# A change to a kernel

A Trainium2 kernel in raw Bass for eight cores. Each change is traced through the code before it is run; then its result is given, and at the end why.

## The inputs

The reference program's inputs, by name, type and shape, before any split over the cores:

~~~text
L0_attn_hidden_states: float32 [1, 2048, 128]
L0_attn_Wq: float32 [128, 128]
L0_attn_bq: float32 [128]
L0_attn_Wk: float32 [128, 128]
L0_attn_bk: float32 [128]
L0_attn_Wv: float32 [128, 128]
L0_attn_bv: float32 [128]
L0_attn_Wo: float32 [128, 128]
L0_attn_bo: float32 [128]
L0_attn_rel_W: float32 [3, 256]
L0_attn_rel_b: float32 [3]
L0_attn_logical_bias: float32 [16, 3]
L0_attn_gate_W: float32 [16, 128]
L0_attn_gate_b: float32 [16]
L0_ffn_Wr1: float32 [128, 64]
L0_ffn_br1: float32 [64]
L0_ffn_ln_scale: float32 [64]
L0_ffn_ln_bias: float32 [64]
L0_ffn_Wr2: float32 [64, 8]
L0_ffn_br2: float32 [8]
L0_ffn_W1: float32 [8, 128, 1024]
L0_ffn_b1: float32 [8, 1024]
L0_ffn_W2: float32 [8, 512, 128]
L0_ffn_b2: float32 [8, 128]
~~~

## The kernel

This version passes the check below. Parts that the changes do not touch are left out, as marked.

~~~python
from contextlib import ExitStack
import concourse.bass as bass
from concourse import mybir
F32 = mybir.dt.float32
F16 = mybir.dt.float16
I32 = mybir.dt.int32
ALU = mybir.AluOpType
ACT = mybir.ActivationFunctionType
AX_X = mybir.AxisListType.X
P = 128
NCORES = 8
S, D = 2048, 128
H, HD = 16, 8
T = S // P
OWN = S // NCORES
QT = OWN // P
NS = 512
FC = S // NS
CT = NS // P
GROUPS, SIDES, GH = 4, 2, 2
SIDE = P // SIDES
PIECE = GH * HD
LOW_QUERIES, SHIFT_ROW, LOW_KEYS = PIECE, 2 * PIECE, 3 * PIECE
SHIFT_UNIT = 32.0
UQ = P // GH
UNITS = OWN // UQ
STEPS = UNITS * T
PAIRS = GROUPS * FC
# ... lines 29 to 34 stand in the diff
JC = CW // P
CAP = 2.0 ** 62
VG, VH = 4, 2
VP = H // VH
VW = VH * HD + 1
E, F = 8, 512
FT = F // P
R1 = 64
# ... lines 43 to 50 left out
LATER = [("wvT", D), ("woT", GH * D), ("bv", VP * HD), ("bo", D), ("diag", IB), ("wr1", R1), ("br1", R1), ("lns", R1), ("lnb", R1),
         ("wr2", E), ("br2", E), ("b2", D), ("before", E * E), ("b1", E * 2 * FT)]
AT, n = {}, 0
for _name, _w in FIRST + LATER:
    AT[_name] = slice(n, n + _w)
# ... lines 56 to 59 left out
def build(nc, x, consts, w1, w2, out):
    a_dram = nc.dram_tensor("a_parts", [2, OWN, 4, H], F16, kind="Internal").ap()
    p_dram = nc.dram_tensor("p_parts", [QT * HALVES, P, 4, CW], F16, kind="Internal").ap()
    ctx = ExitStack()
    with ctx:
        def sb(name, shape, dt, c=ctx):
            return c.enter_context(nc.sbuf_tensor(name, shape, dt))
        def sem(name, c=ctx):
            return c.enter_context(nc.semaphore(name))
# ... lines 69 to 83 left out
        layer(nc, sb, sem, locals())
# ... lines 85 to 103 left out
def variance_and_bits(nc, dve, done, eps, g, t):
    variance_with_eps(nc, done, eps, g, slice(t, t + 1))
# ... lines 106 to 112 left out
def improve_root(nc, dve, done, g, t):
    for i in range(ROOT_TURNS):
        newton_root(nc, dve, done, g, slice(t, t + 1), 3 * i)
# ... lines 116 to 127 left out
def layer(nc, sb, sem, g):
# ... lines 129 to 131 left out
    p_dram, a_dram, w1, w2, out = g["p_dram"], g["a_dram"], g["w1"], g["w2"], g["out"]
    with ExitStack() as ctx:
# ... lines 134 to 142 left out
        qum = sb("qum", [P, GROUPS, OWN], F16, ctx)
        qud = sb("qud", [P, GROUPS, OWN], F16, ctx)
        qb = sb("qb", [P, UNITS, GROUPS, GH, UQ], F16, ctx)
# ... lines 146 to 152 left out
        turn = sb("turn", [P, QT, 4], F32, ctx)
        gates = sb("gates", [P, QT * H + UNITS * HPS], F32, ctx)
        gate = gates[:, 0:QT * H].rearrange("p (t h) -> p t h", t=QT)
# ... lines 156 to 158 left out
        gparts = sb("gparts", [P, 2, QT, 2, 2, H], F16, ctx)
        ast = sb("ast", [P, QT * BLOCKS, H], F16, ctx)
        diag = sb("diag", [P, IB], F16, ctx)
        acur = sb("acur", [P, QT, BLOCKS * H, IB], F16, ctx)
        ex = sb("ex", [P, QT, 2, 2, NS], F32, ctx)
        prob = sb("prob", [P, QT, HALVES, 2, CW], F32, ctx)
# ... lines 165 to 167 left out
        stacks = {(0, 0): pst[:, 0], (0, 1): pst[:, 1], (1, 0): pst2, (1, 1): pst[:, 0]}
# ... lines 169 to 184 left out
        lgt = sb("lgt", [P, QT, E], F32, ctx)
        pairs = sb("pairs", [P, E, E], F32, ctx)
        same = sb("same", [P, E, E], F32, ctx)
        chosen = sb("chosen", [P, QT, E], F32, ctx)
        row = sb("row", [P, QT], F32, ctx)
        apart = sb("apart", [P, QT, E], F32, ctx)
        wts = sb("wts", [P, QT, E], F32, ctx)
        down_wts = sb("down_wts", [P, QT, E], F32, ctx)
        wtT = sb("wtT", [E, QT, P], F32, ctx)
        b1s = sb("b1s", [P, E, 2 * FT], F32, ctx)
        G = sb("G", [P, PACE, P], F32, ctx)
        hid = sb("hid", [P, 2, FT, P], F32, ctx)
        w1p = prob[:, :, :, :, :].rearrange("p t c r k -> p (t c r k)").bitcast(F16).rearrange(
            "p (e a n) -> p e a n", e=E, a=2)
# ... lines 199 to 205 stand in the diff
                 "w1_in0", "w1_in1", "w2_in", "w_sc", "w_hi", "w_lo", "b1_sc", "xn2", "xt2_ps", "xt2", "x_hi", "x_lo", "h_ps",
                 "gelu_exp", "hT_ps", "hT", "l_ps", "sig", "wd", "wT_ps", "wT", "b2_ps", "b2_in", "x2ps", "x1ps", "gl", "hd",
                 "yps", "acc", "out"]
        s = {name: sem("a_" + name, ctx) for name in names}
        for c in range(FC):
            s[f"x{c}"] = sem(f"a_x{c}", ctx)
        for half in range(HALVES):
            s[f"k_in{half}"] = sem(f"a_k_in{half}", ctx)
            for w in range(P // UQ):
                s[f"st_in{half}{w}"] = sem(f"a_st_in{half}{w}", ctx)
        for w in range(P // UQ):
            s[f"p_out{w}"] = sem(f"a_p_out{w}", ctx)
        for t in range(QT):
            for name in ("ag", "rs", "h", "hrs", "hg", "r", "w"):
                s[f"{name}{t}"] = sem(f"e_{name}{t}", ctx)
# ... lines 221 to 226 stand in the diff
        OWN_QUERIES = (1, 2)
        NATURAL = 3
        BUSY_BANKS = (7, 3)
        ROUTE = (6, 7)
        X2_BANKS, X1_BANKS = (0, 2, 4), (1, 3, 5)
        SUM_BANK = 6
        HIDDEN = QT * E * FT
# ... lines 234 to 236 left out
        def cols(c):
            return slice(c * NS, (c + 1) * NS)
        def unit(n):
            return divmod(n, P // UQ)
        def relation_sums(t, c):
            half, at = divmod(c, FC // HALVES)
            return prob[:, t, half, :, at * NS:(at + 1) * NS]
        def hidden(n):
            rest, ft = divmod(n, FT)
            t, e = divmod(rest, E)
            return t, e, ft, rest
        def half_of(t, c):
            return t * HALVES + c
        def parts_of(t, c):
            return pp[:, half_of(t, c) % 2].rearrange("p (r n) k -> p r n k", n=2)
        with nc.Block() as block:
            @block.sync
            def _(sp):
                xv = x_view(g["x"])
                for c in range(FC):
                    sp.dma_start(xs[:, CT * c:CT * (c + 1), :], xv[:, CT * c:CT * (c + 1), :]).then_inc(s[f"x{c}"], 16)
                sp.dma_start(cst[:, N_FIRST:], g["consts"][:, N_FIRST:]).then_inc(s["later"], 16)
                def stack_keys(half):
                    sp.wait_ge(s["kl"], 2 * (half + 1))
                    here = slice(half * CW, (half + 1) * CW)
                    for first, part in ((0, kh), (LOW_QUERIES, kh), (LOW_KEYS, kl)):
                        for v in range(SIDES):
                            sp.dma_start(kst[v * SIDE + first:v * SIDE + first + PIECE, :, here],
                                         part[v * SIDE:(v + 1) * SIDE, here]).then_inc(s[f"k_in{half}"], 16)
                def stack_probabilities(t, c):
                    k = half_of(t, c)
                    sp.wait_ge(s["hi"], 2 * (k + 1))
                    sp.wait_ge(s["lo"], 2 * (k + 1))
                    if (t, c) == (0, 1):
                        for half in range(HALVES):
                            sp.wait_ge(s[f"k_in{half}"], K_INS)
                    if (t, c) == (1, 0):
                        sp.wait_ge(s["sum0"], FC)
                        sp.wait_ge(s["sum1"], FC)
                    if (t, c) == (1, 1):
                        sp.wait_ge(s["scores"], T + JC)
                    for w in range(P // UQ):
                        mine = slice(w * UQ, (w + 1) * UQ)
# ... lines 280 to 292 stand in the diff
                for z in range(2):
                    sp.dma_start(a_dram[z].rearrange("(t p) a h -> p t (a h)", p=P),
# ... lines 295 to 305 stand in the diff
                    elif e == 1:
                        sp.wait_ge(s["kc"], FC)
                        sp.wait_ge(s["v_ps"], FC)
# ... lines 309 to 324 stand in the diff
                for t in range(QT):
                    sp.wait_ge(s["acc"], E * (t + 1))
                    sp.dma_start(out[t * P:(t + 1) * P, :], xs[:, t, :]).then_inc(s["out"], 16)
                sp.wait_ge(s["out"], 16 * QT)
            @block.gpsimd
            def _(pool):
                nc.gpsimd.memset(ones[:, :], 1.0).then_inc(s["w_small"], 1)
# ... lines 332 to 335 left out
                pool.wait_ge(s["first"], 16)
                nc.gpsimd.tensor_tensor(wnat[:, 0:2], C("relI")[:, 0:2], C("relI")[:, 2:3].to_broadcast([P, 2]),
                                        ALU.subtract).then_inc(s["w_nat"], 1)
                nc.gpsimd.tensor_copy(wnat[:, 2:], C("gateT")).then_inc(s["w_nat"], 1)
                nc.gpsimd.tensor_tensor(drb[:, :], C("relb")[:, 0:2], C("relb")[:, 2:3].to_broadcast([P, 2]),
                                        ALU.subtract).then_inc(s["w_nat"], 1)
# ... lines 342 to 348 left out
                for r in range(3):
                    nc.gpsimd.tensor_scalar(dJb[:, r, :], ones[:, :], dJ[:, r:r + 1], 1.0, ALU.mult,
                                            ALU.mult).then_inc(s["w_rel"], 1)
                nc.gpsimd.tensor_scalar(wqs[:, :, :].rearrange("p g n -> p (g n)"), C("wqS"), QSCALE, 1.0,
                                        ALU.mult, ALU.mult).then_inc(s["w_q"], 1)
                nc.gpsimd.tensor_scalar(bqs[:, :], C("bqS"), QSCALE, 1.0, ALU.mult, ALU.mult).then_inc(s["w_q"], 1)
                nc.gpsimd.tensor_copy(zm[:, :], C("zmask")).then_inc(s["w_q"], 1)
# ... lines 356 to 361 stand in the diff
                    t, w = unit(n)
                    blocks = slice(n * UB, (n + 1) * UB)
                    rows = slice(w * UB * H, (w + 1) * UB * H)
                    nc.gpsimd.tensor_tensor(
                        acur[:, t, rows, :],
                        ast[:, blocks, :].rearrange("p b (h a) -> p (b h) a", a=1).to_broadcast([P, UB * H, IB]),
                        diag[:, :].rearrange("p (a i) -> p a i", a=1).to_broadcast([P, UB * H, IB]),
# ... lines 369 to 376 left out
                def lows(t, c, first=0, classes=2):
                    end = first + classes
                    pool.wait_ge(s["hi"], 2 * half_of(t, c) + end)
                    a = parts_of(t, c)
                    nc.gpsimd.tensor_tensor(a[:, first:end, 1, :], prob[:, t, c, first:end, :], a[:, first:end, 0, :],
                                            ALU.subtract).then_inc(s["lo"], classes)
                def highs(t, c):
                    for w in range(P // UQ):
                        pool.wait_ge(s[f"p_out{w}"], 16 * (c + 1))
                    for r in range(2):
                        pool.wait_ge(s["prob"], 2 * half_of(t, c) + r + 1)
                        nc.gpsimd.tensor_copy(parts_of(t, c)[:, r, 0, :], prob[:, t, c, r, :]).then_inc(s["hi"], 1)
                def queries(n):
                    full = [P, GROUPS, GH, UQ]
                    mine = qud[:, :, n * UQ:(n + 1) * UQ]
                    nc.gpsimd.tensor_tensor(qb[:, n], mine.rearrange("p g (a i) -> p g a i", a=1).to_broadcast(full),
                                            zm[:, :].rearrange("p (a z b) -> p a z b", a=1, b=1).to_broadcast(full),
                                            ALU.mult).then_inc(s["qb"], 1)
                pool.wait_ge(s["qud"], GROUPS)
# ... lines 396 to 399 left out
                for c in range(FC // HALVES, FC):
                    sums(0, c)
                pool.wait_ge(s["a_in"], 16 * 2 * SIDES)
# ... lines 403 to 411 left out
                    queries(n)
                    diagonal(n)
                nc.gpsimd.tensor_tensor(xs[:, 0:QT, :], xs[:, 0:QT, :],
                                        C("bo").rearrange("p (a d) -> p a d", a=1).to_broadcast([P, QT, D]),
                                        ALU.add).then_inc(s["bo"], 1)
                b1 = C("b1").rearrange("p (e n) -> p e n", e=E)
                nc.gpsimd.tensor_copy(b1s[:, :, FT:], b1[:, :, FT:]).then_inc(s["b1_sc"], 1)
# ... lines 419 to 425 stand in the diff
                    pool.wait_ge(s["w_hi"], e + 1)
# ... lines 427 to 442 stand in the diff
            @block.scalar
            def _(act):
                act.dma_start(cst[:, 0:N_FIRST], g["consts"][:, 0:N_FIRST]).then_inc(s["first"], 16)
                act.preload_act_table_set("natural_log_exp_and_others")
                def root(c):
                    rough_root(nc, act, s["rs"], g, slice(CT * c, CT * (c + 1)), ROOT_STEPS * c)
                def tokens(c):
# ... lines 450 to 454 left out
                def high_queries():
                    act.wait_ge(s["w_q"], 4)
                    for gr in range(GROUPS):
                        act.wait_ge(s["q_ps"], gr // 2 * 2 + 2)
                        nc.scalar.activation(qum[:, gr, :], banks[OWN_QUERIES[gr // 2]][:, gr % 2 * OWN:(gr % 2 + 1) * OWN],
                                             ACT.Identity, bias=bqm[:, gr:gr + 1], scale=C("qmask")).then_inc(s["qum"], 1)
                def relation_exps(c, t):
                    act.wait_ge(s["turn"], 3)
                    if c >= 2:
                        act.wait_ge(s[f"sum{t}"], c - 1)
                    for e in range(4):
# ... lines 466 to 468 left out
                        nc.scalar.activation(to, banks[row % 4], ACT.Exp, bias=turn[:, t, e:e + 1],
                                             scale=1.0 if e == 2 else -1.0).then_inc(s["ex"], 1)
                def logarithm(t, c, r):
                    act.wait_ge(s[f"sum{t}"], (c + 1) * FC // HALVES)
                    a = prob[:, t, c, r, :]
                    nc.scalar.activation(a, a, ACT.Ln, bias=1.0).then_inc(s["ln"], 1)
                def probability(t, c, r):
                    act.wait_ge(s["ln"], 2 * half_of(t, c) + r + 1)
                    a = prob[:, t, c, r, :]
                    nc.scalar.activation(a, a, ACT.Exp, scale=-1.0).then_inc(s["prob"], 1)
# ... lines 479 to 482 left out
                def highs(c, r):
                    act.wait_ge(s["prob"], 2 * half_of(0, c) + r + 1)
                    nc.scalar.copy(parts_of(0, c)[:, r, 0, :], prob[:, 0, c, r, :]).then_inc(s["hi"], 1)
# ... lines 486 to 499 left out
                act.wait_ge(s["nat"], 3)
                nc.scalar.activation(gates[:, :], gates[:, :], ACT.Exp, scale=-1.0).then_inc(s["gexp"], 1)
# ... lines 502 to 509 left out
                for r in range(2):
                    highs(0, r)
# ... lines 512 to 520 left out
                highs(1, 0)
                def shift_rows(n):
                    act.wait_ge(s["sh_ps"], n + 1)
                    act.wait_ge(s["qb"], n + 1)
                    row = SIDE + SHIFT_ROW
                    nc.scalar.copy(qb[row:row + GH, n].rearrange("p g z i -> p (g z i)"),
# ... lines 527 to 537 left out
                def copy_transposed(n):
# ... lines 539 to 542 left out
                    nc.scalar.copy(attT[:, :, w * UQ:(w + 1) * UQ],
# ... lines 544 to 562 left out
                    nc.scalar.activation(apart[:, t, :], apart[:, t, :], f, scale=scale).then_inc(s["sig"], 1)
                def gelu(n):
                    t, e, ft, _ = hidden(n)
                    act.wait_ge(s["x2ps"], n + 1)
                    if n == 0:
                        act.wait_ge(s["b1_sc"], 2)
                    if n >= PACE:
                        act.wait_ge(s["hd"], n - PACE + 1)
# ... lines 571 to 576 stand in the diff
                               ROUTE_AT["copy_hidden"]: (copy_hidden, 0), ROUTE_AT["sigmoid"]: (sigmoid, 0)})
                for k in range(STEPS):
                    n, j = divmod(k, T)
                    exps(k)
                    if n > 0 and j == 0:
                        copy_outputs(n - 1)
                    if n > 0 and j == OUT_TRANSPOSE_AT - 1:
# ... lines 584 to 598 left out
            @block.vector
            def _(dve):
                def statistics(c):
# ... lines 602 to 611 left out
                    return slice(CT * c, CT * (c + 1))
# ... lines 613 to 617 left out
                def root(c):
                    newton_root(nc, dve, s["rs"], g, slice(CT * c, CT * (c + 1)), ROOT_STEPS * c)
# ... lines 620 to 634 left out
                dve.wait_ge(s["nat_ps"], 1)
                dve.wait_ge(s["w_nat"], 3)
                nat = banks[NATURAL][:, 0:QT * (2 + H)].rearrange("p (t n) -> p t n", t=QT)
                nc.vector.tensor_tensor(alpha[:, :, :], nat[:, :, 0:2],
                                        drb[:, :].rearrange("p (a n) -> p a n", a=1).to_broadcast([P, QT, 2]),
                                        ALU.add).then_inc(s["nat"], 1)
                nc.vector.tensor_tensor(gate, nat[:, :, 2:],
                                        C("gateb").rearrange("p (a n) -> p a n", a=1).to_broadcast([P, QT, H]),
                                        ALU.add).then_inc(s["nat"], 1)
                nat2 = banks[NATURAL][:, P:P + UNITS * HPS].rearrange("p (n h) -> p n h", n=UNITS)
                nc.vector.tensor_tensor(gate2, nat2,
                                        C("gateb2").rearrange("p (a n) -> p a n", a=1).to_broadcast([P, UNITS, HPS]),
                                        ALU.add).then_inc(s["nat"], 1)
                dve.wait_ge(s["nat"], 1)
                nc.vector.tensor_scalar(turn[:, :, 0:2], alpha[:, :, :], -1.0, None, ALU.mult).then_inc(s["turn"], 1)
                nc.vector.tensor_tensor(turn[:, :, 2], alpha[:, :, 1], alpha[:, :, 0], ALU.subtract).then_inc(s["turn"], 1)
                nc.vector.tensor_tensor(turn[:, :, 3], alpha[:, :, 0], alpha[:, :, 1], ALU.subtract).then_inc(s["turn"], 1)
                for gr in range(GROUPS):
                    dve.wait_ge(s["qum"], gr // 2 * 2 + 2)
                    nc.vector.scalar_tensor_tensor(qud[:, gr, :], banks[OWN_QUERIES[gr // 2]][:, gr % 2 * OWN:(gr % 2 + 1) * OWN],
                                                   bqs[:, gr:gr + 1], qum[:, gr, :], ALU.add,
                                                   ALU.subtract).then_inc(s["qud"], 1)
                low_keys(1)
                dve.wait_ge(s["gexp"], 1)
                nc.vector.tensor_scalar(gates[:, :], gates[:, :], 1.0, None, ALU.add).then_inc(s["gate"], 1)
                dve.wait_ge(s["gate"], 1)
                nc.vector.reciprocal(gates[:, :], gates[:, :]).then_inc(s["gate"], 1)
                dve.wait_ge(s["w_small"], 4)
                nc.vector.scalar_tensor_tensor(dL[:, 2, :], dL[:, 0, :], 0.0, dL[:, 1, :], ALU.max, ALU.max).then_inc(s["gate"], 1)
                dve.wait_ge(s["gate"], 3)
                for r in range(2):
                    nc.vector.tensor_tensor(gated[:, :, r, :], gate, dL[:, r:r + 1, 0:H].to_broadcast([P, QT, H]),
                                            ALU.mult).then_inc(s["gate"], 1)
                nc.vector.scalar_tensor_tensor(gtop[:, :, :], gate2, 1.0 / SHIFT_UNIT,
                                               dL[:, 2:3, H:].to_broadcast([P, UNITS, HPS]), ALU.mult, ALU.mult).then_inc(s["gate"], 1)
                dve.wait_ge(s["gate"], 6)
                for t in range(QT):
                    twice = gated[:, t, :, :].rearrange("p r (a h) -> p r a h", a=1).to_broadcast([P, 2, 2, H])
                    nc.vector.tensor_copy(gparts[:, 0, t], twice).then_inc(s["gparts"], 1)
                for t in range(QT):
                    twice = gated[:, t, :, :].rearrange("p r (a h) -> p r a h", a=1).to_broadcast([P, 2, 2, H])
                    dve.wait_ge(s["gparts"], t + 1)
                    nc.vector.tensor_tensor(gparts[:, 1, t], twice, gparts[:, 0, t], ALU.subtract).then_inc(s["gparts"], 1)
                def sums(c):
                    dve.wait_ge(s["ex"], EXPS * c + 4)
                    a = relation_sums(0, c)
                    nc.vector.tensor_tensor(a, a, ex[:, 0, c % 2, :, :], ALU.add).then_inc(s["add0"], 1)
                    dve.wait_ge(s["add0"], c + 1)
                    nc.vector.tensor_scalar(a, a, CAP, None, ALU.min).then_inc(s["sum0"], 1)
                def cap_last():
# ... lines 685 to 694 stand in the diff
                        nc.vector.reduce_max(mx[:, m:m + 1], psM[:, m % 2, :], AX_X).then_inc(s["mxused"], 1)
                def two_maxima(n, p):
                    if p == 0:
                        dve.wait_ge(s["mrow"], n)
                    for i, v in enumerate((1, 0)):
                        m = SIDES * p + v
                        dve.wait_ge(s["mxs"], MAXS * n + SIDES * p + i + 1)
                        nc.vector.reduce_max(mx[:, m:m + 1], psM[:, v, :], AX_X).then_inc(s["mxused"], 1)
                def shift(n):
# ... lines 704 to 709 left out
                    for z in range(GH):
                        half = slice(z * UQ, (z + 1) * UQ)
                        nc.vector.scalar_tensor_tensor(
                            shpad[half, :, :].rearrange("p g (v r) -> p g v r", v=SIDES)[:, :, :, SHIFT_ROW + z],
                            mrow[half, :].rearrange("p (g v) -> p g v", v=SIDES), -1.0 / SHIFT_UNIT,
                            gtop[half, n, :].rearrange("p (g v) -> p g v", v=SIDES), ALU.mult,
                            ALU.subtract).then_inc(s["sh"], 1)
                def shift_rows(n):
                    dve.wait_ge(s["sh_ps"], n + 1)
                    dve.wait_ge(s["qb"], n + 1)
                    nc.vector.tensor_copy(qb[SHIFT_ROW:SHIFT_ROW + GH, n].rearrange("p g z i -> p (g z i)"),
                                          psX[SHIFT_ROW:SHIFT_ROW + GH, :]).then_inc(s["shrow"], 1)
                def normalize(n):
# ... lines 723 to 728 left out
                    for z in range(GH):
                        half = slice(z * UQ, (z + 1) * UQ)
                        nc.vector.tensor_tensor(att[half, :, :].rearrange("p (a r) d -> p a r d", a=VP // VG),
                                                v[half, :, :, z * HD:(z + 1) * HD],
                                                den[half, :, :].rearrange("p a (r b) -> p a r b", b=1)
                                                .to_broadcast([UQ, VP // VG, VG, HD]), ALU.mult).then_inc(s["att"], 1)
# ... lines 735 to 795 left out
                def rank(t):
# ... lines 797 to 800 left out
                    nc.vector.tensor_tensor(l, banks[ROUTE[t]][:, 3 * P:3 * P + E], C("br2"), ALU.add).then_inc(done, 1)
                    dve.wait_ge(done, 1)
                    mine = l.rearrange("p (e a) -> p e a", a=1).to_broadcast([P, E, E])
                    other = l.rearrange("p (a e) -> p a e", a=1).to_broadcast([P, E, E])
                    nc.vector.tensor_tensor(pairs[:, :, :], other, mine, ALU.is_gt).then_inc(done, 1)
                    nc.vector.tensor_tensor(same[:, :, :], other, mine, ALU.is_equal).then_inc(done, 1)
# ... lines 807 to 810 left out
                    nc.vector.tensor_tensor(flat(same), flat(same), C("before"), ALU.mult).then_inc(done, 1)
# ... lines 812 to 821 left out
                def compare(t):
# ... lines 823 to 826 left out
                    nc.vector.scalar_tensor_tensor(apart[:, t, :], l, 2.0, row[:, t:t + 1].to_broadcast([P, E]), ALU.mult,
# ... lines 828 to 841 left out
                def copy_weights(t):
                    dve.wait_ge(s["wT_ps"], t + 1)
                    nc.vector.tensor_copy(wtT[:, t, :], banks[ROUTE[t]][0:E, 0:P]).then_inc(s["wT"], 1)
# ... lines 845 to 858 left out
                def gather(to):
                    t, e = divmod(to, E)
# ... lines 861 to 870 left out
                low_keys(2)
                low_keys(3)
                maxima(0, 2)
                sums(1)
                maxima(2, CAP_AT)
                cap_last()
                maxima(CAP_AT, MAXS)
# ... lines 878 to 884 stand in the diff
                    if n + 1 < UNITS and j == SHIFT_AT:
                        shift(n + 1)
                    for of, p in PAIRS_AT[k]:
                        two_maxima(of, p)
                    if n + 1 < UNITS and j == SHIFT_AT:
                        shift_rows(n + 1)
                    if n > 0 and j == OUTPUTS_AT:
# ... lines 892 to 919 left out
                last = QT - 1
# ... lines 921 to 927 left out
                for n in range(HIDDEN):
# ... lines 929 to 932 left out
                    if n in beside:
                        beside[n](last)
                    if ft == FT - 2 and to > 0:
                        gather(to - 1)
                gather(QT * E - 1)
            @block.tensor
            def _(pe):
                pe.wait_ge(s["first"], 16)
# ... lines 941 to 950 left out
                def natural():
                    pe.wait_ge(s["w_nat"], 3)
# ... lines 953 to 955 left out
                    for n in range(UNITS):
                        for z in range(GH):
                            ins = nc.tensor.matmul(banks[NATURAL][z * UQ:(z + 1) * UQ, P + n * HPS:P + (n + 1) * HPS],
                                                   xT[:, n * UQ:(n + 1) * UQ],
                                                   wnat[:, 2 + H + z * HPS:2 + H + (z + 1) * HPS], start=True, stop=True)
                    ins.then_inc(s["nat_ps"], 1)
                def own_queries():
                    pe.wait_ge(s["w_q"], 4)
                    for gr in range(GROUPS):
                        nc.tensor.matmul(banks[OWN_QUERIES[gr // 2]][:, gr % 2 * OWN:(gr % 2 + 1) * OWN], wqs[:, gr, :],
                                         xT[:, 0:OWN], start=True, stop=True).then_inc(s["q_ps"], 1)
                def logits(c, r):
                    row = 3 * c + r
                    if row in OWN_QUERIES:
                        pe.wait_ge(s["qud"], 2 * OWN_QUERIES.index(row) + 2)
                    if row == NATURAL:
                        pe.wait_ge(s["nat"], 3)
# ... lines 973 to 985 left out
                def max_product(n, m, out):
                    c, gr, v = max_of(m)
                    side = slice(v * SIDE, (v + 1) * SIDE)
                    nc.tensor.matmul(out, qb[side, n, gr].rearrange("p z i -> p (z i)"), kst[side, gr, cols(c)],
                                     start=True, stop=True).then_inc(s["mxs"], 1)
                def maxima(lo, hi):
                    for m in range(lo, hi):
                        if m == 0:
                            pe.wait_ge(s["qb"], 1)
# ... lines 995 to 997 left out
                def one_maximum(n, p, v):
                    if p == 0:
                        pe.wait_ge(s["qb"], n + 1)
                    pe.wait_ge(s["mxused"], MAXS * n + (SIDES * p - v if p > 0 else 0))
                    max_product(n, SIDES * p + v, psM[:, v, :])
# ... lines 1003 to 1013 left out
                    for gr in range(GROUPS):
                        ins = nc.tensor.transpose(psX[:, gr * P:(gr + 1) * P], shpad[:, gr, :], C("ident"))
                    ins.then_inc(s["sh_ps"], 1)
                def score_bank(k, v):
                    return psS[:, k % 2, v * NS:(v + 1) * NS]
                def bias(k, block, v, own):
                    n, j = divmod(k, T)
# ... lines 1021 to 1027 stand in the diff
                                            start=own and block == 0, stop=not own and block == UB - 1,
                                            skip_group_check=True)
                def bias_waits(k):
                    n, j = divmod(k, T)
                    t, w = unit(n)
                    c, jj = divmod(j, JC)
                    if j == 0:
                        pe.wait_ge(s["acur"], n + 2)
                    if jj == 0:
                        pe.wait_ge(s[f"st_in{c}{w}"], ST_INS * (t + 1))
                    if k == 0:
                        pe.wait_ge(s["ex"], EXPS * FC)
                    if k >= 2:
                        pe.wait_ge(s["exps"], k - 1)
                def own_biases(k):
                    bias_waits(k)
                    for block in range(UB):
                        for v in range(SIDES):
                            bias(k, block, v, True)
                def other_biases(k):
                    pe.wait_ge(s["own"], SIDES * (k + 1))
                    for block in range(UB):
                        for v in range(SIDES):
                            ins = bias(k, block, v, False)
                    ins.then_inc(s["scores"], 1)
                def product(k, gr, v):
                    n, j = divmod(k, T)
                    side = slice(v * SIDE, (v + 1) * SIDE)
                    ins = nc.tensor.matmul(score_bank(k, v)[:, gr * P:(gr + 1) * P], kst[side, gr, j * P:(j + 1) * P],
                                           qb[side, n, gr].rearrange("p z i -> p (z i)"), start=False, stop=False,
# ... lines 1058 to 1060 left out
                def shift_ready(k):
                    n, j = divmod(k, T)
                    if j == 0:
                        pe.wait_ge(s["shrow"], SIDES * (n + 1))
                def products(k):
                    shift_ready(k)
                    for gr in range(GROUPS):
                        for v in range(SIDES):
                            product(k, gr, v)
                def scores_beside_maxima(k, n, p):
                    other_biases(k - 1)
                    one_maximum(n, p, 1)
                    bias_waits(k)
                    for block in range(UB):
                        bias(k, block, 0, True)
# ... lines 1076 to 1078 left out
                    for block in range(UB):
                        bias(k, block, 1, True)
                        if block % 2 == 0:
                            product(k, 2 + block // 2, 0)
# ... lines 1083 to 1085 left out
                def times_v(k):
# ... lines 1087 to 1090 left out
                    for a in range(VP // VG):
                        for r in range(VG):
                            at = a * VG + r
                            ins = nc.tensor.matmul(psO[32 * r:32 * r + VW, a * P:(a + 1) * P], V[:, j, at, :],
                                                   ET[:, k % 2, at * P:(at + 1) * P], start=j == 0 and a == 0,
# ... lines 1096 to 1125 left out
                def router_logits(t):
                    pe.wait_ge(s["hT"], t + 1)
                    nc.tensor.matmul(banks[ROUTE[t]][:, 3 * P:3 * P + E], hT[:, t, :], C("wr2")[0:R1, :],
                                     start=True, stop=True).then_inc(s["l_ps"], 1)
                def transpose_weights(t):
                    pe.wait_ge(s[f"w{t}"], 1)
                    nc.tensor.transpose(banks[ROUTE[t]][0:E, 0:P], wts[:, t, :], C("ident")).then_inc(s["wT_ps"], 1)
                def weighted_b2(t):
                    pe.wait_ge(s["wT"], t + 1)
                    nc.tensor.matmul(banks[ROUTE[t]][:, 2 * P:3 * P], wtT[:, t, :], C("b2")[0:E, :],
                                     start=True, stop=True).then_inc(s["b2_ps"], 1)
                def up(n):
# ... lines 1138 to 1146 left out
                    for half, done, used, bank in ((1, "x2ps", "gl", X2_BANKS[n % PACE]), (0, "x1ps", "hd", X1_BANKS[n % PACE])):
                        if n >= PACE:
                            pe.wait_ge(s[used], n - PACE + 1)
                        here = slice(half * F + ft * P, half * F + (ft + 1) * P)
                        for k, (wpart, xpart) in enumerate(((0, 0), (0, 1), (1, 0))):
                            ins = nc.tensor.matmul(banks[bank][:, 0:P], w1p[:, e, wpart, here], xp[:, xpart, t, :],
                                                   start=k == 0, stop=k == 2)
                        ins.then_inc(s[done], 1)
                def down(to, ft):
                    t, e = divmod(to, E)
# ... lines 1157 to 1173 left out
                pe.wait_ge(s["w_rel"], 3)
# ... lines 1175 to 1217 left out
                    own_biases(k)
                beside = {ROUTE_AT["transpose_tokens"]: transpose_tokens, ROUTE_AT["router_hidden"]: router_hidden,
                          ROUTE_AT["transpose_hidden"]: transpose_hidden, ROUTE_AT["router_logits"]: router_logits}
                for k in range(STEPS):
                    n, j = divmod(k, T)
                    pairs = PAIRS_AT[k]
                    if k > 1 and pairs:
# ... lines 1225 to 1235 stand in the diff
                        pe.wait_ge(s["zero_o"], 1)
                    if k > 1:
                        times_v(k - 2)
                    if n > 0 and j == OUTPUTS_AT:
                        outputs(n - 1)
                    if n > 0 and j == OUT_TRANSPOSE_AT:
                        out_transpose(n - 1)
# ... lines 1243 to 1248 left out
                other_biases(STEPS - 1)
# ... lines 1250 to 1260 left out
                for n in range(2, HIDDEN):
                    t, e, ft, to = hidden(n)
                    up(n)
                    if to > 0:
                        for part in DOWN_AT[ft]:
                            down(to - 1, part)
                    if n in beside:
                        beside[n](UNITS - 1 if n == LAST_AT["out_transpose"] else QT - 1)
                for part in range(FT):
                    down(QT * E - 1, part)
def x_view(x):
    return x.rearrange("(t p) d -> p t d", p=P)
def max_of(m):
    c, rest = divmod(m, SIDES * GROUPS)
    return c, rest // SIDES, rest % SIDES
# ... lines 1276 to 1297 left out
def kernel(**inputs):
    import numpy as np
    import concourse.bacc as bacc
    from concourse.bass_utils import run_bass_kernel_spmd
    g = {n: np.asarray(inputs["L0_" + n]) for n in _NAMES}
    packed = np.zeros((P, N_CONST), np.float32)
    def put(name, a):
        packed[:, AT[name]] = a
    put("wvT", g["attn_Wv"].T)
    def by_tile(a):
        return a.reshape(SIDES, GROUPS, GH, HD, -1)
    put("wkC", by_tile(g["attn_Wk"]).transpose(0, 2, 3, 1, 4).reshape(D, D).T)
    put("bkC", by_tile(g["attn_bk"]).transpose(0, 2, 3, 1, 4).reshape(D, 1))
    wo = g["attn_Wo"].T.reshape(VP, GH, HD, D).transpose(0, 2, 1, 3)
    packed[:VP * HD, AT["woT"]] = wo.reshape(VP * HD, GH * D)
    def by_side(a):
        return a.reshape(SIDES, GROUPS, GH, -1).transpose(2, 1, 0, 3)
    gate_w = by_side(g["attn_gate_W"]).reshape(H, D)
    put("gateT", np.concatenate([g["attn_gate_W"], gate_w]).T)
    put("relI", g["attn_rel_W"][:, :D].T)
    put("relJ", g["attn_rel_W"][:, D:].T)
    wq = by_tile(g["attn_Wq"]).reshape(SIDES, GROUPS, PIECE, D).transpose(1, 0, 2, 3)
    bq = by_tile(g["attn_bq"]).reshape(SIDES, GROUPS, PIECE, 1).transpose(1, 0, 2, 3)
    wq_rows = np.zeros((GROUPS, SIDES, 4, PIECE, D), np.float32)
    bq_rows = np.zeros((GROUPS, SIDES, 4, PIECE, 1), np.float32)
# ... lines 1323 to 1325 left out
    put("wqS", wq_rows.reshape(GROUPS * P, D).T)
    put("bqS", bq_rows.reshape(GROUPS, P).T)
    low = np.zeros((SIDES, 4, PIECE), np.float32)
    low[:, 1] = 1
    put("qmask", low.reshape(P, 1))
    put("zmask", np.tile(np.repeat(np.eye(GH, dtype=np.float32), HD, axis=0), (P // PIECE, 1)))
    put("gateb2", np.repeat(by_side(g["attn_gate_b"]).reshape(GH, HPS), UQ, axis=0))
    bias = g["attn_logical_bias"]
    sides = np.repeat(by_side(bias).reshape(GH, HPS, 3).transpose(0, 2, 1), UQ, axis=0)
    put("bias", np.concatenate([np.broadcast_to(bias.T, (P, 3, H)), sides], 2).reshape(P, -1))
    bv = g["attn_bv"].reshape(VP, GH, HD).transpose(1, 0, 2)
    put("bv", np.repeat(bv.reshape(GH, VP * HD), UQ, axis=0))
    for name, src in (("bo", "attn_bo"), ("relb", "attn_rel_b"), ("gateb", "attn_gate_b"),
# ... lines 1339 to 1345 stand in the diff
    put("before", np.tri(E, E, -1, dtype=np.float32).reshape(1, -1))
    put("b1", g["ffn_b1"].reshape(E, 2 * FT, P).transpose(2, 0, 1).reshape(P, -1))
    shared = {"consts": packed, "w1": np.ascontiguousarray(inputs["L0_ffn_W1"]),
              "w2": np.ascontiguousarray(inputs["L0_ffn_W2"])}
    x = np.asarray(inputs["L0_attn_hidden_states"])[0]
    in_maps = [{"x": np.ascontiguousarray(np.concatenate([x[c * OWN:], x[:c * OWN]])), **shared} for c in range(NCORES)]
    nc = bacc.Bacc("TRN2", target_bir_lowering=False, num_devices=1)
# ... lines 1353 to 1356 left out
    return np.concatenate([r.results[c]["out"] for c in range(NCORES)]).reshape(1, S, D)
~~~

## The check

Each version is built for the chip and then run in the instruction-level simulator with its race detector on. The run must end, and the outputs must be finite and agree with the reference within bounds. A version can fail by a data race, a semaphore race, a deadlock, NaN or inf, wrong values, a read of memory that it has not written, or a refusal by the build. The simulator fills memory that was never written with NaN and refuses most reads of bytes that still belong to an earlier tile.

## Change 1, to the kernel above

~~~diff
--- before.py
+++ after.py
@@ -29,6 +29,7 @@
 MAXS = SIDES * PAIRS
 HPS = H // SIDES
 IB = 8
+WHOLE_ROWS, ROWS = 4 * IB, 6 * IB
 BLOCKS = P // IB // SIDES
 HALVES = 2
 CW = S // HALVES
@@ -199,7 +200,7 @@
         w2s = pst[:, 1].rearrange("p b k -> p (b k)").bitcast(F32).rearrange("p (e n d) -> p e n d", e=E, n=FT)
         w1raw = [xs[:, T - 2 * F // D:, :].rearrange("p t d -> p (t d)"), xT[:, S - 2 * F:]]
         names = ["first", "later", "bn", "rs", "xn", "tr", "xt", "kc", "kh", "kl", "units", "w_small", "w_q",
-                 "w_nat", "w_rel", "q_ps", "qum", "qud", "qb", "nat_ps", "nat", "turn", "gexp", "gate", "gparts", "a_out", "a_in",
+                 "w_nat", "w_rel", "q_ps", "qum", "qud", "qb", "nat_ps", "nat", "turn", "gexp", "gate", "gparts", "zero_a", "a_out", "a_in",
                  "v_ps", "v", "v_ones", "b_ps", "ex", "add0", "add1", "add_last", "sum0", "sum1", "ln", "prob", "hi", "lo",
                  "acur", "mxs", "mxused", "mrow", "zero_sh", "sh", "sh_ps", "shrow", "zero_o", "own", "scores",
                  "exps", "av", "osb", "o_ps", "den", "att", "attb", "aT_ps", "aT", "y_ps", "bo", "y", "st",
@@ -221,6 +222,7 @@
         K_INS = 16 * 3 * SIDES
         UB = UQ // IB // SIDES
         ST_INS = 16 * 2 * SIDES
+        AHEAD = 2
         QSCALE = float(HD) ** -0.5
         TRANSPOSED = VALUES = (7, 4)
         KEYS = (5, 6, 7, 4)
@@ -280,13 +282,18 @@
                         sp.dma_start(p_dram[k, mine], pp[mine, k % 2]).then_inc(s[f"p_out{w}"], 16)
                     for w in range(P // UQ):
                         mine = slice(w * UQ, (w + 1) * UQ)
-                        by_row = p_dram[k, mine].rearrange("(b v i) a n -> v (i a) b n", v=SIDES, i=IB)
+                        whole = p_dram[k, mine].rearrange("(b v i) a n -> v (i a) b n", v=SIDES, i=IB)
+                        high = p_dram[k, mine, 0:4:2].rearrange("(b v i) r n -> v (i r) b n", v=SIDES, i=IB)
                         sp.wait_ge(s[f"p_out{w}"], 16 * (k + 1))
-                        for v in range(SIDES):
-                            for z in range(2):
-                                first = v * SIDE + z * (SIDE // 2)
-                                sp.dma_start(stacks[t, c][first:first + SIDE // 2, w * UB:(w + 1) * UB, :],
-                                             by_row[v]).then_inc(s[f"st_in{c}{w}"], 16)
+                        asked = ST_INS // 16 * t
+                        for first, last, part in ((0, WHOLE_ROWS, whole), (WHOLE_ROWS, ROWS, high)):
+                            for v in range(SIDES):
+                                if asked >= ST_INS // 16 * t + AHEAD:
+                                    sp.wait_ge(s[f"st_in{c}{w}"], 16 * (asked - AHEAD + 1))
+                                sp.dma_start(stacks[t, c][v * SIDE + first:v * SIDE + last, w * UB:(w + 1) * UB, :],
+                                             part[v]).then_inc(s[f"st_in{c}{w}"], 16)
+                                asked += 1
+                    sp.wait_ge(s[f"st_in{c}{P // UQ - 1}"], ST_INS * (t + 1))
                 sp.wait_ge(s["units"], 1)
                 stack_keys(0)
                 sp.wait_ge(s["gparts"], 2 * QT)
@@ -295,11 +302,12 @@
                                  gparts[:, z].rearrange("p t r n h -> p t (r n h)")).then_inc(s["a_out"], 16)
                 stack_keys(1)
                 sp.wait_ge(s["a_out"], 16 * 2)
+                sp.wait_ge(s["zero_a"], 1)
                 for z in range(2):
-                    from_queries = a_dram[z].rearrange("(b v i) a h -> v (i a) b h", v=SIDES, i=IB)
+                    first, last = ((0, WHOLE_ROWS), (WHOLE_ROWS, ROWS))[z]
+                    from_queries = a_dram[z][:, 0:4:1 + z].rearrange("(b v i) a h -> v (i a) b h", v=SIDES, i=IB)
                     for v in range(SIDES):
-                        first = v * SIDE + z * (SIDE // 2)
-                        sp.dma_start(ast[first:first + SIDE // 2, :, :], from_queries[v]).then_inc(s["a_in"], 16)
+                        sp.dma_start(ast[v * SIDE + first:v * SIDE + last, :, :], from_queries[v]).then_inc(s["a_in"], 16)
                 def load_w1(e):
                     if e == 0:
                         sp.wait_ge(s["xn"], T)
@@ -309,16 +317,18 @@
                         sp.wait_ge(s["b_ps"], 3 * FC)
                     else:
                         sp.wait_ge(s["w_lo"], e - 1)
-                    sp.dma_start(w1raw[e % 2], w1[e, :, :]).then_inc(s[f"w1_in{e % 2}"], 16)
+                    for half in range(2):
+                        if half:
+                            sp.wait_ge(s[f"w1_in{e % 2}"], 16 * (2 * (e // 2) + 1))
+                        here = slice(half * F, (half + 1) * F)
+                        sp.dma_start(w1raw[e % 2][:, here], w1[e, :, here]).then_inc(s[f"w1_in{e % 2}"], 16)
                 for c in range(HALVES):
                     stack_probabilities(0, c)
                 load_w1(0)
                 load_w1(1)
-                stack_probabilities(1, 0)
-                load_w1(2)
-                load_w1(3)
-                stack_probabilities(1, 1)
-                for e in range(E // QT, E):
+                for c in range(HALVES):
+                    stack_probabilities(1, c)
+                for e in range(2, E):
                     load_w1(e)
                 sp.wait_ge(s["scores"], 2 * T)
                 sp.dma_start(w2s, w2.rearrange("e (n p) d -> p e n d", p=P)).then_inc(s["w2_in"], 16)
@@ -356,6 +366,7 @@
                 pool.wait_ge(s["w_q"], 3)
                 nc.gpsimd.tensor_scalar(bqm[:, :], bqs[:, :], C("qmask"), 1.0, ALU.mult, ALU.mult).then_inc(s["w_q"], 1)
                 nc.gpsimd.memset(V[:, :, :, VW - 1:VW], 1.0).then_inc(s["v_ones"], 1)
+                nc.gpsimd.memset(ast[:, :, :], 0.0).then_inc(s["zero_a"], 1)
                 pool.wait_ge(s["later"], 16)
                 nc.gpsimd.tensor_copy(diag[:, :], C("diag")).then_inc(s["acur"], 1)
                 def diagonal(n):
@@ -419,7 +430,7 @@
                 nc.gpsimd.tensor_scalar(b1s[:, :, 0:FT], b1[:, :, 0:FT], WSCALE, 1.0, ALU.mult, ALU.mult).then_inc(s["b1_sc"], 1)
                 def split_w1(e):
                     raw = w1raw[e % 2]
-                    pool.wait_ge(s[f"w1_in{e % 2}"], 16 * (e // 2 + 1))
+                    pool.wait_ge(s[f"w1_in{e % 2}"], 32 * (e // 2 + 1))
                     nc.gpsimd.tensor_scalar(raw, raw, WSCALE, 1.0, ALU.mult, ALU.mult).then_inc(s["w_sc"], 1)
                     pool.wait_ge(s["w_sc"], e + 1)
                     nc.gpsimd.tensor_copy(w1p[:, e, 0, :], raw).then_inc(s["w_hi"], 1)
@@ -427,16 +438,14 @@
                     nc.gpsimd.tensor_tensor(w1p[:, e, 1, :], raw, w1p[:, e, 0, :], ALU.subtract).then_inc(s["w_lo"], 1)
                 pool.wait_ge(s["hi"], 2 * HALVES)
                 pool.wait_ge(s["lo"], 2 * HALVES)
-                split_w1(0)
                 highs(1, 0)
                 lows(1, 0)
-                split_w1(1)
-                split_w1(2)
+                for e in range(2):
+                    split_w1(e)
                 highs(1, 1)
                 lows(1, 1)
-                split_w1(3)
                 pool.wait_ge(s["lo"], 2 * QT * HALVES)
-                for e in range(E // QT, E):
+                for e in range(2, E):
                     split_w1(e)
                 for roots in ("rs1", "hrs1"):
                     improve_root_beside(nc, pool, s[roots], g, QT - 1)
@@ -571,6 +580,7 @@
                     nc.scalar.activation(G[:, n % PACE, :], banks[X2_BANKS[n % PACE]][:, 0:P], ACT.Gelu_apprx_tanh,
                                          bias=b1s[:, e, FT + ft:FT + ft + 1], scale=1.0 / WSCALE).then_inc(s["gl"], 1)
                 shift_rows(0)
+                highs(1, 1)
                 pieces = [(step, 1, c, r) for c in range(HALVES) for step in (logarithm, probability) for r in range(2)]
                 beside = dict(zip((2, 4, 6, 8, 10, 12, 14, 17), pieces))
                 beside.update({ROUTE_AT["copy_tokens"]: (copy_tokens, 0), ROUTE_AT["router_gelu"]: (router_gelu, 0),
@@ -685,10 +695,6 @@
                     dve.wait_ge(s["add_last"], FC // HALVES)
                     a = prob[:, 0, HALVES - 1, :, :]
                     nc.vector.tensor_scalar(a, a, CAP, None, ALU.min).then_inc(s["sum0"], FC // HALVES)
-                def highs(t, c, r):
-                    dve.wait_ge(s["prob"], 2 * half_of(t, c) + r + 1)
-                    dve.wait_ge(s["hi"], 2 * half_of(t, c) + r)
-                    nc.vector.tensor_copy(parts_of(t, c)[:, r, 0, :], prob[:, t, c, r, :]).then_inc(s["hi"], 1)
                 def maxima(lo, hi):
                     for m in range(lo, min(hi, MAXS)):
                         dve.wait_ge(s["mxs"], m + 1)
@@ -878,7 +884,6 @@
                 dve.wait_ge(s["v"], FC)
                 nc.vector.memset(psO[:, :], 0.0).then_inc(s["zero_o"], 1)
                 shift(0)
-                highs(0, 1, 1)
                 shift_rows(0)
                 for k in range(STEPS):
                     n, j = divmod(k, T)
@@ -1021,7 +1026,7 @@
                     t, w = unit(n)
                     c, jj = divmod(j, JC)
                     rows = v if own else 1 - v
-                    side, b, at = slice(rows * SIDE, (rows + 1) * SIDE), w * UB + block, (SIDES * block + rows) * IB
+                    side, b, at = slice(rows * SIDE, rows * SIDE + ROWS), w * UB + block, (SIDES * block + rows) * IB
                     return nc.tensor.matmul(score_bank(k, v).rearrange("p (h i) -> p h i", h=HPS)[:, :, at:at + IB],
                                             stacks[t, c][side, b, jj * P:(jj + 1) * P],
                                             acur[side, t, b * H + HPS * v:b * H + HPS * (v + 1), :],
@@ -1225,11 +1230,12 @@
                         scores_beside_maxima(k, *pairs[0])
                         pairs = pairs[1:]
                     else:
-                        if k > 0:
+                        if k > 1:
                             other_biases(k - 1)
-                        if k > 1:
                             own_biases(k)
                         products(k)
+                        if k == 0:
+                            other_biases(0)
                     for of, p in pairs:
                         two_maxima(of, p)
                     if k == 2:
@@ -1339,7 +1345,11 @@
                       ("br1", "ffn_br1"), ("lns", "ffn_ln_scale"), ("lnb", "ffn_ln_bias"), ("br2", "ffn_br2")):
         put(name, g[src][None, :])
     put("ident", np.eye(P, dtype=np.float32))
-    put("diag", np.tile(np.repeat(np.eye(IB, dtype=np.float32), 4, axis=0), (2 * SIDES, 1)))
+    eye = np.eye(IB, dtype=np.float32)
+    side_rows = np.zeros((SIDE, IB), np.float32)
+    side_rows[0:WHOLE_ROWS] = np.repeat(eye, 4, axis=0)
+    side_rows[WHOLE_ROWS:ROWS] = np.repeat(eye, 2, axis=0)
+    put("diag", np.tile(side_rows, (SIDES, 1)))
     put("wr1", g["ffn_Wr1"])
     packed[:R1, AT["wr2"]] = g["ffn_Wr2"]
     packed[:E, AT["b2"]] = g["ffn_b2"]
~~~

### Trace

1. Hunks in order.
 - Constants `WHOLE_ROWS, ROWS` = 32, 48.
 - New semaphore `zero_a`; `AHEAD = 2`.
 - `stack_probabilities`: stack rows per side become 32 whole plus 16 high. The `st_in{c}{w}` DMAs are throttled, and a closing wait is added.
 - `ast` loads: the same row split, with a `zero_a` wait.
 - `load_w1`: two halves per expert; sync order changed.
 - Pool: memset of `ast`, wait 32 per load, splits reordered.
 - Scalar gains `highs(1, 1)`; vector loses `highs(0, 1, 1)`.
 - `bias` contracts 48 rows.
 - PE: `other_biases(0)` moves to k = 0.
 - Host: `diag` gets the new row pattern.

2. Row layout. The p_dram index a is (r n), with n = 0 high and n = 1 low. `whole` gives (i a) = 8*4 = 32 rows per side. `high` takes a = 0, 2, so (i r) = 16 rows. Strides merge: r steps 2*CW and i steps 4*CW = 2*(2*CW). For `ast`, z = 0 takes step 1 (32 rows of the gate's high part). z = 1 takes `0:4:2` (16 rows of its low part), with a stride of 32 elements and i stride 64, which merges. `diag` repeats the identity 4 times, then 2 times, in the same order. The sum is gate_hi*(p_hi+p_lo) + gate_lo*p_hi; only low times low is dropped. Block counts: 64/16 = 4 = UB for stacks, 256/16 = 16 for `ast`. Values hold.

3. Are unwritten rows 48..63 of a side read? `bias` reads `rows * SIDE` to `rows * SIDE + 48` of stacks and `acur`. `diagonal` reads all of `ast`, and rows 48..63 and 112..127 come from the memset. The memset is ordered before the loads by `sp.wait_ge(s["zero_a"], 1)`. The four loads give 64, which equals `pool.wait_ge(s["a_in"], 16 * 2 * SIDES)`. The pool memset precedes the wait for `later` and needs no sync work, so no cycle arises. `diag` is zero there as well.

4. `load_w1` counts. e = 0: half 0 brings `w1_in0` to 16, half 1 waits 16*(0+1) = 16, then 32; the split waits 32*1. e = 2: half 1 waits 16*3 = 48, the end is 64, and the split waits 64. e = 6: half 1 waits 112, the end is 128, and the split waits 128. Only one DMA is outstanding on the semaphore at each intermediate wait, and e >= 2 starts after `w_lo >= e - 1`, so the old content has been split. These waits are unambiguous.

5. Do the reordered splits overwrite live `prob`? Expert e covers 2048 halves = 1024 words, one (t, c, r) block. Experts 0 and 1 cover (0,0,0) and (0,0,1), after `hi >= 4` and `lo >= 4`. Experts 2..7 start after `lo >= 8`. Pool `highs(1, 1)` needs `p_out >= 32`, which comes from stack (0,1), issued before the loads. Sync stack (1,0) needs hi, lo >= 6, which pool gives before split 0. Stack (1,1) needs 8 and does not depend on loads 2..7. No cycle is visible.

6. Scalar `highs(1, 1)` is the local `highs(c, r)`: it waits `prob >= 4` and writes `parts_of(0, 1)[:, 1, 0, :]`, the bytes the removed vector call wrote. The removed `hi >= 3` wait ordered vector behind scalar; all four increments now come from scalar. It now sits behind `shift_rows(0)`, which needs `sh_ps >= 1` and `qb >= 1`. Whether pool's `lows(0, 1)` precedes something PE needs before that transpose lies in left-out lines. The PE loop waits for `st_in1*` only at j = 8.

7. PE order. k = 0: products(0), then `other_biases(0)` waits own >= 2, which those products supply. k = 1: products(1) only. k = 2: other(1) through either branch. Each k occurs once, and the last is `other_biases(STEPS - 1)`. Own and other use different row tiles in one bank, and the `own` wait still separates them. A 48-row contraction from partition 0 or 64 stays in its half of the array, and its output keeps its bank.

8. The stack throttle. ST_INS // 16 = 4, so for t = 0 `asked` starts at 0.
 - asked 0: DMA A, no wait.
 - asked 1: DMA B, no wait.
 - asked 2: `sp.wait_ge(s[f"st_in{c}{w}"], 16 * (2 - 2 + 1))`, i.e. >= 16. A and B are both in flight and both `then_inc` 16 on this semaphore.
 - asked 3: >= 32, with B and C possibly in flight, and A too if B's increments met the first wait.
 For t = 1 the numbers are 80 and 96, with the same two outstanding DMAs.

9. Is A's completion ordered before B's? Both are issued by sync. The Trainium skill page "DMA: Bandwidth & Descriptors" states that completion is not FIFO per issuing engine, and that two DMAs in flight on one semaphore let a partial threshold be met by the later one's early completions. So >= 16 can be met by A's 16, by B's, or by a mixture. No line orders the two increments. This is a wait that different increments can meet.

10. Does it matter that the throttle guards no data? The bytes are guarded by PE's `ST_INS * (t + 1)` wait, so wrong data does not follow. The ambiguity of the wait itself remains. The old code waited on these semaphores only at full batch totals. Other printed partial counts have one DMA outstanding (`p_out{w}`, and the halves in step 4) or separate semaphores (`x{c}`).

11. The closing wait, `st_in{c}1 >= 64*(t+1)`, is a full total and is met by DMAs already issued. It neither hangs nor helps the waits in step 8.

12. Weighing: layout, zeroing, counts and PE order hold. The one concrete fault is the throttle wait, reached on every schedule at the first `stack_probabilities(0, 0)`, before scores exist. A hang through the moved scalar copy stays an unseen possibility. The forecast is that the check reports a semaphore race on `st_in00`; a pass remains possible only if the detector treats DMAs of one queue as completing in order.

Verdict before the run: it fails with a semaphore race (chance of passing: 36 in 100).

### Result

The version failed with a semaphore race.

~~~text
SemaphoreRace: SP (I-89) waits for semaphore $201 a_st_in00 >= 16, which can be met by SP (I-86) (incremented it to 16) and also by SP (I-87) (incremented it to 32): on hardware the wait may pass after either.
~~~

## Trying a fix

Steps 8 and 9 found it: I-86 and I-87 are DMAs A and B, both in flight when I-89 waits for a_st_in00 >= 16. A repair can wait for everything issued so far; waiting at each second request does so and still leaves at most `AHEAD` outstanding.

~~~diff
--- before.py
+++ after.py
@@ -289,6 +289,6 @@
                         for first, last, part in ((0, WHOLE_ROWS, whole), (WHOLE_ROWS, ROWS, high)):
                             for v in range(SIDES):
-                                if asked >= ST_INS // 16 * t + AHEAD:
-                                    sp.wait_ge(s[f"st_in{c}{w}"], 16 * (asked - AHEAD + 1))
+                                if asked > ST_INS // 16 * t and asked % AHEAD == 0:
+                                    sp.wait_ge(s[f"st_in{c}{w}"], 16 * asked)
                                 sp.dma_start(stacks[t, c][v * SIDE + first:v * SIDE + last, w * UB:(w + 1) * UB, :],
                                              part[v]).then_inc(s[f"st_in{c}{w}"], 16)
~~~

The throttle now waits for 32 after two requests at t = 0 and for 96 after six at t = 1, so every issued increment is counted and later ones follow the wait. Each waited DMA is already issued, so no new cycle arises, and the batch total stays 64 per t. The remaining risk is a hidden second fault in the reordered splits, the moved scalar copy or left-out lines. Chance of passing: 70 in 100.

The patched version passed the check.

The run confirms that full-count waits cure the fault for the check; the patched version was not run on a chip. The third request now waits for both earlier ones, giving up their overlap with it. "Still leaves at most `AHEAD` outstanding" holds only per semaphore: two DMAs of w = 0 may be in flight when w = 1 issues two more. No other printed place needs mending, and no hunk was tested alone.

## Why change 1 failed

The deciding rule is in the Trainium skill page "DMA: Bandwidth & Descriptors": completion is not FIFO per issuing engine, and DMAs in flight on one semaphore can fill a partial threshold together. Before the change the only printed wait on `st_in{c}{w}` was PE's `ST_INS * (t + 1)`, a full total. On a chip the throttle guards no bytes; an early pass only loosens the pacing (not run).

On a chip. Only the checker objects to this; by the code and the pages no harm to the result on a chip follows (not run).

The trace in hindsight. The forecast was right and reached the real cause: step 8 counted the DMAs outstanding at the wait, and step 9 supplied the rule on completion order. The waits counted in step 4 and the 1024 words per expert in step 5 hold. The result settles the doubt in step 12: for the wait on their shared semaphore, the detector does not treat these two DMAs of one queue as completing in order. The possible hang in step 6, through scalar `highs(1, 1)` behind `shift_rows(0)`, rested on left-out lines. The patched version keeps that copy there and ends, so that doubt is closed as well. Step 10 rightly saw that no data depended on the throttle.

To carry over. When a change adds a wait for part of a semaphore's total to pace DMAs, count the DMAs in flight on that semaphore at the wait. If a later one can supply the count before the one meant, the wait is ambiguous, even on one issuing queue.
